# A change to a kernel

A Trainium2 kernel in raw Bass. Each change is traced through the code before it is run; then its result is given, and at the end why.

## The inputs

From the reference program:

~~~python
kernel_name = 'mk_early_fusion_d1_tok_img768_r4_8fd924'
~~~

The reference program's inputs, by name, type and shape:

~~~text
x: float32 [64, 96, 96, 3]
txt: float32 [64, 32, 192]
L0_tok_W: float32 [768, 192]
L0_tok_b: float32 [192]
L0_attn_Wq: float32 [192, 192]
L0_attn_Wk: float32 [192, 192]
L0_attn_Wv: float32 [192, 192]
L0_attn_Wo: float32 [192, 192]
L0_attn_proj: float32 [64, 16]
L0_ffn_in_weight: float32 [768, 192]
L0_ffn_in_bias: float32 [768]
L0_ffn_out_weight: float32 [768, 192]
~~~

## The kernel

This version passes the check below. Parts that the changes do not touch are left out, as marked.

~~~python
from contextlib import ExitStack
import numpy as np
import concourse.bass as bass
from concourse import mybir
from concourse.alu_op_type import AluOpType as ALU
F32 = mybir.dt.float32
F32R = mybir.dt.float32r
ACT = mybir.ActivationFunctionType
AX_X = mybir.AxisListType.X
P = 128
IMAGES, SIDE, CHANNELS, PATCH = 64, 96, 3, 16
GRID = SIDE // PATCH
PATCHES = GRID * GRID
TEXT = 32
SEQ = PATCHES + TEXT
DIM, HEADS = 192, 12
DH = DIM // HEADS
FEAT = 64
PATCH_DIM = PATCH * PATCH * CHANNELS
KC = PATCH_DIM // P
HID = 768
HC = HID // P
LN_EPS = 1e-5
KERNEL_EPS = 1e-4
REST = DIM - P
PAIRS = HEADS // 2
HALF = DIM // 2
VW = DH + 1
QUAD = 32
G = 4
GROUPS = IMAGES // G
GT = G * SEQ
EMB_TILES = IMAGES * PATCHES // P
SUB = 2
LOADS = 3
BODY = SUB * LOADS
ROUNDS = EMB_TILES // BODY
# ... lines 38 to 43 stand in the diff
    return max(value, 0) if isinstance(value, int) else value
class Weights:
    def __init__(self, nc, ctx):
        def sb(name, shape, dt=F32):
            return ctx.enter_context(nc.sbuf_tensor(name, shape, dt))
# ... lines 49 to 55 left out
        self.ident = sb("ident", [P, P])
        self.w1a_hi = sb("w1a_hi", [P, HID], F32R)
        self.w1a_lo = sb("w1a_lo", [P, HID], F32R)
        self.w1b_hi = sb("w1b_hi", [P, HID], F32R)
        self.w1b_lo = sb("w1b_lo", [P, HID], F32R)
        self.w2_parts = sb("w2_parts", [P, HC, 2, DIM], F32R)
        self.b1 = sb("b1_sb", [P, HC])
class Embedding:
    def __init__(self, nc, ctx, raw, acc, x_tiles, tok_w, tok_b, patches):
        def sb(name, shape, dt=F32):
            return ctx.enter_context(nc.sbuf_tensor(name, shape, dt))
        def sem(name):
            return ctx.enter_context(nc.semaphore(name))
        self.nc, self.raw, self.acc = nc, raw, acc
        self.x_tiles, self.tok_w, self.tok_b, self.patches = x_tiles, tok_w, tok_b, patches
        self.w_raw = sb("emb_w_raw", [P, KC, DIM])
        self.w_parts = sb("emb_w_parts", [P, KC, 2, DIM], F32R)
        self.bias = sb("emb_bias", [P, DIM])
        self.x_hi = sb("emb_x_hi", [P, RING, KC, P], F32R)
        self.x_lo = sb("emb_x_lo", [P, RING, KC, P], F32R)
        self.part = sb("emb_part", [P, RING, DIM])
# ... lines 77 to 85 left out
        self.stored = [sem(f"emb_stored{s}") for s in range(RING)]
    def sync_first(self, sp):
        def load(n):
            sp.dma_start(self.raw[n], self.x_tiles[n]).then_inc(self.loaded[n], 16)
# ... lines 90 to 94 left out
    def sync_tile(self, sp, r, u, more=True):
# ... lines 96 to 138 left out
    def tensor_tile(self, pe, r, u):
# ... lines 140 to 142 left out
        for c in range(KC):
# ... lines 144 to 146 left out
            last = self.nc.tensor.matmul(self.acc[s][:, 0:DIM], self.x_lo[:, s, c], self.w_parts[:, c, 0],
                                         start=False, stop=(c == KC - 1), skip_group_check=True)
        last.then_inc(self.mm_done, 1)
    def rounds(self, eng, tile, between=lambda: None):
        for u in range(BODY):
            tile(eng, 0, u)
        between()
# ... lines 154 to 160 stand in the diff
        def ps(name, shape):
            return ctx.enter_context(nc.psum_tensor(name, shape, F32))
        def sem(name):
            return ctx.enter_context(nc.semaphore(name))
        eps_tile = sb("eps_tile", [P, 1])
        pow_tile = sb("pow_tile", [SEQ, G])
        ln_eps = sb("ln_eps", [SEQ, G])
        h_in = sb("h_in", [SEQ, G, DIM])
        bn_st = sb("bn_st", [SEQ, G, 6])
        bn_mv = sb("bn_mv", [SEQ, G, 2])
        var_eps = sb("var_eps", [SEQ, G])
        rstd = sb("rstd", [SEQ, G])
        carrier = sb("carrier", [1, 1])
        xn = sb("xn", [SEQ, G, DIM])
        xt0 = sb("xt0", [P, 2, GT], F32R)
        xt1 = sb("xt1", [P, GT], F32R)
# ... lines 177 to 194 left out
        h_res = sb("h_res", [SEQ, G, DIM])
        h_out = sb("h_out", [SEQ, G, DIM])
        tr = [ps("tr0", [P, 512]), ps("tr1", [P, 512])]
        pj_banks = ps("pj", [P, 2, 512])
        pj = [pj_banks[:, 0], pj_banks[:, 1]]
        wide = ps("wide", [P, 4, 512])
        w0_raw, w1_raw, w1a_raw, w1b_raw = (kp_all[:, b] for b in range(G))
        w2_raw = qp[:].rearrange("p q t -> p (q t)")[:, 0:HC * DIM].rearrange("p (c n) -> p c n", c=HC)
        raw = [sb(f"emb_raw{n}", [P, KC, SUB * P])[:] for n in range(LOADS)]
# ... lines 204 to 207 left out
        const_pool = sem("const_pool")
# ... lines 209 to 213 left out
        ffn_weights = sem("ffn_weights")
        h_loaded = sem("h_loaded")
        stats = sem("stats")
        moments = sem("moments")
        var_ready = sem("var_ready")
        rstd_ready = sem("rstd_ready")
        xn_ready = sem("xn_ready")
        x_transposed = sem("x_transposed")
        xt_hi = sem("xt_hi")
        xt_lo = sem("xt_lo")
# ... lines 224 to 229 left out
        v_ready = sem("v_ready")
# ... lines 231 to 242 left out
        qp_exp = sem("qp_exp")
# ... lines 244 to 254 left out
        ot_lo = sem("ot_lo")
        wo_mm = sem("wo_mm")
# ... lines 257 to 268 stand in the diff
        def pipeline(eng, emit):
            def single(i):
                emit(i, i % 2, [0 <= i + d < GROUPS for d in (-2, -1, 0, 1, 2)])
            for i in range(LOOP_FROM):
                single(i)
# ... lines 274 to 280 stand in the diff
        def _(sp):
            def load_tokens(g, dst, done):
# ... lines 283 to 286 left out
            def load(g):
                sp.wait_ge(xn_ready, since(G * g))
                load_tokens(g, h_in, h_loaded)
# ... lines 290 to 295 stand in the diff
                for j in range(3):
                    for row in (0, 2):
# ... lines 298 to 326 left out
            for s in range(RING):
                sp.wait_ge(e.stored[s], 16 * EMB_TILES // RING)
            load_residual(0)
            def emit(i, par, exists):
                prev2, prev, cur, nxt, nxt2 = exists
# ... lines 332 to 349 stand in the diff
                nc.gpsimd.memset(v_aug[s][:], 1.0).then_inc(const_pool, 1)
            nc.gpsimd.memset(bounds[:], 0.0).then_inc(const_pool, 1)
            nc.gpsimd.memset(context[:], 0.0).then_inc(const_pool, 1)
# ... lines 353 to 388 left out
            def root(g):
                pool.wait_ge(moments, G * (g + 1))
                pool.wait_ge(xn_ready, since(G * g))
# ... lines 392 to 398 stand in the diff
                      (w2_raw, w.w2_parts[:, :, 0], w.w2_parts[:, :, 1]))
            for value, hi, lo in splits:
                chained(ffn_weights, nc.gpsimd.tensor_copy(hi, value))
                chained(ffn_weights, nc.gpsimd.tensor_tensor(lo, value, hi.bitcast(F32), ALU.subtract))
            root(1)
            def emit(i, par, exists):
# ... lines 405 to 410 stand in the diff
                        nc.gpsimd.tensor_tensor(kp[:, b], kp[:, b],
                                                eps_tile[0:SEQ].to_broadcast([SEQ, HEADS * FEAT]),
                                                ALU.add).then_inc(kp23_ready, 1)
                    for p in range(PAIRS):
                        pool.wait_ge(qp_exp, PAIRS * i + p + 1)
# ... lines 416 to 421 stand in the diff
                act.wait_ge(v_mm, since(G * g))
                act.wait_ge(x_transposed, 2 * g + 1)
                nc.scalar.activation(xt0[:, 0], pj[1][:, 0:GT], ACT.Copy).then_inc(xt_hi, 1)
                act.wait_ge(x_transposed, 2 * g + 2)
                nc.scalar.activation(xt1[0:REST], pj[0][0:REST, 0:GT], ACT.Copy).then_inc(xt_hi, 1)
# ... lines 427 to 465 left out
            def output_hi(g):
                act.wait_ge(wo_mm, since(G * g))
                act.wait_ge(o_transposed, 2 * g + 1)
                nc.scalar.activation(ot0[:, 0], pj[1][:, 0:GT], ACT.Copy).then_inc(ot_hi, 1)
                act.wait_ge(o_transposed, 2 * g + 2)
                nc.scalar.activation(ot1[0:REST], pj[0][0:REST, 0:GT], ACT.Copy).then_inc(ot_hi, 1)
            e.rounds(act, e.scalar_tile)
            for u in range(BODY):
                e.scalar_tile(act, ROUNDS - 1, u)
                if u == 2:
                    transposed_hi(0)
# ... lines 477 to 483 stand in the diff
                if prev:
                    copy_context(i - 1, 0)
                if cur:
                    for b in range(G):
# ... lines 488 to 493 stand in the diff
                    qk_parts(i + 1, 1 - par, range(4))
                if cur:
                    exp_k(i)
                    exp_q(i, (0, 1))
                if prev:
                    output_hi(i - 1)
# ... lines 500 to 505 stand in the diff
                dve.wait_ge(h_loaded, 32 * (g + 1))
                for b in range(G):
                    nc.vector.bn_stats(bn_st[:, b], h_in[:, b]).then_inc(stats, 1)
                dve.wait_ge(stats, G * (g + 1))
                nc.vector.memset(carrier[:], 0.0)
                for b in range(G):
                    nc.vector.bn_aggr(bn_mv[:, b], bn_st[:, b]).then_inc(moments, 1)
            def norm(g):
                dve.wait_ge(rstd_ready, g + 1)
                dve.wait_ge(x_transposed, since(2 * g))
                for b in range(G):
                    nc.vector.tensor_scalar(xn[:, b], h_in[:, b], bn_mv[:, b, 0:1], rstd[:, b:b + 1],
                                            ALU.subtract, ALU.mult).then_inc(xn_ready, 1)
            def transposed_lo(g):
                dve.wait_ge(xt_hi, 2 * g + 1)
                nc.vector.tensor_tensor(xt0[:, 1], pj[1][:, 0:GT], xt0[:, 0].bitcast(F32),
                                        ALU.subtract).then_inc(xt_lo, 1)
                dve.wait_ge(xt_hi, 2 * g + 2)
                nc.vector.tensor_tensor(xt1[REST:P], pj[0][0:REST, 0:GT], xt1[0:REST].bitcast(F32),
                                        ALU.subtract).then_inc(xt_lo, 1)
# ... lines 526 to 583 left out
            def output_lo(g):
                dve.wait_ge(wo_mm, since(G * g))
                dve.wait_ge(ot_hi, 2 * g + 1)
                nc.vector.tensor_tensor(ot0[:, 1], pj[1][:, 0:GT], ot0[:, 0].bitcast(F32),
                                        ALU.subtract).then_inc(ot_lo, 1)
# ... lines 589 to 600 stand in the diff
            take_moments(0)
            for u in range(BODY):
# ... lines 603 to 608 left out
                    qk_rests(0, (0, 1))
# ... lines 610 to 628 stand in the diff
                    qk_rests(i + 1, (0, 1))
                if cur:
                    bound_of_k(i)
                    bound_of_q(i)
                if nxt:
# ... lines 634 to 638 left out
                if nxt2:
# ... lines 640 to 646 stand in the diff
                pe.wait_ge(xn_ready, G * (g + 1))
                pe.wait_ge(v_ready, since(G * g))
                for cols, out in ((slice(0, P), pj[1]), (slice(P, DIM), pj[0][0:REST])):
                    for b in range(G):
                        last = nc.tensor.transpose(out[:, tok(b)], xn[:, b, cols], w.ident[0:SEQ, 0:SEQ])
                    last.then_inc(x_transposed, 1)
# ... lines 653 to 695 left out
            def transpose_o(g):
                pe.wait_ge(attn_ready, G * (g + 1))
                for cols, out in ((slice(0, P), pj[1]), (slice(P, DIM), pj[0][0:REST])):
                    for b in range(G):
                        last = nc.tensor.transpose(out[:, tok(b)], attn[:, b, cols], w.ident[0:SEQ, 0:SEQ])
                    last.then_inc(o_transposed, 1)
# ... lines 702 to 710 left out
            def diag_of(g, par):
                pe.wait_ge(maxed, 8 * g + 7)
                for c in range(4):
                    last = nc.tensor.matmul(wide[c * QUAD:(c + 1) * QUAD, 0, 0:GT], w.diag_w[:], qk_sq[par][:, c],
                                            start=True, stop=(c >= 2), skip_group_check=True)
                last.then_inc(diag_mm, 1)
            def transpose_bounds(g):
                pe.wait_ge(maxed, 8 * g + 8)
                for b in range(G):
                    nc.tensor.matmul(wide[0:2 * QUAD, 0, tok(b)], bounds[:, b, 0:2 * QUAD], w.ident[0:SEQ, 0:SEQ],
                                     start=False, stop=True, skip_group_check=True)
# ... lines 722 to 733 stand in the diff
                    if b == 0:
                        pe.wait_ge(nbk_ready, g + 1)
                    if b == 1:
                        pe.wait_ge(nbq_ready, g + 1)
# ... lines 738 to 744 stand in the diff
                    for a in range(2):
                        nc.tensor.matmul(banks[:, a], nb_k[:, tok(b)],
                                         w.sel[:, a * 3 * P:(a + 1) * 3 * P], start=True, stop=False,
                                         skip_group_check=True)
                        for j in range(3):
                            last = nc.tensor.matmul(banks[:, a, j * P:(j + 1) * P],
# ... lines 751 to 765 left out
            for u in range(BODY):
# ... lines 767 to 771 left out
                    pe.wait_ge(att_weights, 8)
# ... lines 773 to 779 stand in the diff
                    if prev:
# ... lines 781 to 789 stand in the diff
                    pe.wait_ge(stacked, 16 * 9 * (i + 1))
                    if prev2:
                        pe.wait_ge(res_ready, since(G * (i - 1)))
                    elif prev:
                        pe.wait_ge(qp_exp, since(PAIRS * i))
# ... lines 795 to 811 left out
                if cur:
# ... lines 813 to 818 stand in the diff
                if nxt:
# ... lines 820 to 829 left out
                    transpose_o(i - 1)
# ... lines 831 to 1070 stand in the diff
    a = {k: np.asarray(v) for k, v in inputs.items()}
# ... lines 1072 to 1074 left out
        "x_tiles": x,
# ... lines 1076 to 1093 left out
~~~

## The check

Each version is built for the chip and then run in the instruction-level simulator with its race detector on. The run must end, and the outputs must be finite and agree with the reference within bounds. A version can fail by a data race, a semaphore race, a deadlock, NaN or inf, wrong values, a read of memory that it has not written, or a refusal by the build. The simulator fills memory that was never written with NaN and refuses most reads of bytes that still belong to an earlier tile.

## Change 1, to the kernel above

~~~diff
--- before.py
+++ after.py
@@ -38,6 +38,7 @@
 RING = 3
 FT = 256
 F_ITERS = IMAGES * SEQ // FT
+TT = FT // P
 def split_passes(hi0, lo0, hi1, lo1, x_hi0, x_lo0, x_st1):
     return [(hi0, x_hi0), (lo0, x_hi0), (hi0, x_lo0), (hi1, x_st1), (lo1, x_st1[0:REST])]
 def since(value):
@@ -154,7 +155,217 @@
         with eng.Fori(1, ROUNDS - 1) as r:
             for u in range(BODY):
                 tile(eng, r, u)
-def attention_phase(nc, w, x_tiles, tok_w, tok_b, w_all, proj_t, w1_t, b1, w2, txt, patches, mixed):
+class FeedForward:
+    def __init__(self, nc, ctx, w, e, banks, mixed, mixed_stored, out):
+        def sb(name, shape, dt=F32):
+            return ctx.enter_context(nc.sbuf_tensor(name, shape, dt))
+        def sem(name):
+            return ctx.enter_context(nc.semaphore(name))
+        def cut(buffer, *sizes):
+            letters = " ".join("abcd"[:len(buffer.shape) - 1])
+            flat = buffer.rearrange(f"p {letters} -> p ({letters})")
+            ends = np.cumsum(sizes)
+            return [flat[:, int(end - size):int(end)] for size, end in zip(sizes, ends)]
+        def rows(piece):
+            return piece.rearrange("p (b d) -> p b d", b=TT)
+        self.nc, self.w, self.mixed_stored = nc, w, mixed_stored
+        row, wide_row = TT * DIM, HC * FT
+        h_in0, h_in1, xn = cut(e.raw[0], row, row, row)
+        h_res, part, h_out = cut(e.raw[1], row, row, row)
+        hid, = cut(e.raw[2], wide_row)
+        hid_hi, = cut(e.x_hi[:], wide_row)
+        hid_lo, = cut(e.x_lo[:], wide_row)
+        xt00, xt01, xt10, xt11 = cut(e.w_parts[:], 2 * FT, 2 * FT, FT, FT)
+        self.h_in = [rows(h_in0), rows(h_in1)]
+        self.xn = rows(xn)
+        self.xt0 = [x.rearrange("p (k t) -> p k t", k=2) for x in (xt00, xt01)]
+        self.xt1 = [xt10, xt11]
+        self.hid, self.hid_hi, self.hid_lo = (x.rearrange("p (c t) -> p c t", c=HC) for x in (hid, hid_hi, hid_lo))
+        self.h_res, self.part, self.h_out = rows(h_res), rows(part), rows(h_out)
+        self.pow_tile = sb("f_pow", [P, TT])
+        self.ln_eps = sb("f_ln_eps", [P, TT])
+        self.bn_st = sb("f_bn_st", [P, TT, 6])
+        self.bn_mv = [sb(f"f_bn_mv{s}", [P, TT, 2]) for s in range(2)]
+        self.var_eps = sb("f_var_eps", [P, TT])
+        self.rstd = sb("f_rstd", [P, TT])
+        self.carrier = sb("f_carrier", [1, 1])
+        self.tr, self.up, self.down = banks
+        self.const_pool = sem("f_const_pool")
+        self.h_loaded = sem("f_h_loaded")
+        self.stats = sem("f_stats")
+        self.moments = sem("f_moments")
+        self.var_ready = sem("f_var_ready")
+        self.rstd_ready = sem("f_rstd_ready")
+        self.xn_ready = sem("f_xn_ready")
+        self.x_transposed = sem("f_x_transposed")
+        self.xt_hi = sem("f_xt_hi")
+        self.xt_lo = sem("f_xt_lo")
+        self.up_mm = sem("f_up_mm")
+        self.gelu_done = sem("f_gelu_done")
+        self.hid_hi_ready = sem("f_hid_hi_ready")
+        self.hid_lo_ready = sem("f_hid_lo_ready")
+        self.down_mm = sem("f_down_mm")
+        self.res_loaded = sem("f_res_loaded")
+        self.part_ready = sem("f_part_ready")
+        self.res_ready = sem("f_res_ready")
+        self.stored = sem("f_stored")
+        self.rows_in = mixed.flatten_outer_dims()
+        self.rows_out = out.flatten_outer_dims()
+    def rows(self, dram, g):
+        return dram[bass.ds(g * FT, FT), :].rearrange("(a p) d -> p a d", p=P)
+    def pipeline(self, eng, cycle):
+        def single(i):
+            cycle(eng, i, i % 2, [0 <= i + d < F_ITERS for d in (-2, -1, 0, 1, 2)])
+        single(2)
+        with eng.Fori(3, F_ITERS - 3, 2) as i:
+            cycle(eng, i, 1, [True] * 5)
+            cycle(eng, i + 1, 0, [True] * 5)
+        for i in range(F_ITERS - 2, F_ITERS + 2):
+            single(i)
+    def load(self, sp, g, par):
+        if isinstance(g, int) and g < GROUPS:
+            sp.wait_ge(self.mixed_stored, 16 * (g + 1))
+        sp.wait_ge(self.xn_ready, since(TT * g))
+        sp.dma_start(self.h_in[par][:], self.rows(self.rows_in, g)).then_inc(self.h_loaded, 16)
+    def load_residual(self, sp, g):
+        sp.wait_ge(self.part_ready, since(TT * g))
+        sp.dma_start(self.h_res[:], self.rows(self.rows_in, g)).then_inc(self.res_loaded, 16)
+    def root(self, pool, g, par):
+        pool.wait_ge(self.moments, TT * (g + 1))
+        pool.wait_ge(self.xn_ready, since(TT * g))
+        self.nc.gpsimd.tensor_tensor(self.var_eps[:], self.bn_mv[par][:, :, 1], self.ln_eps[:],
+                                     ALU.add).then_inc(self.var_ready, 1)
+        pool.wait_ge(self.var_ready, g + 1)
+        self.nc.gpsimd.tensor_tensor(self.rstd[:], self.var_eps[:], self.pow_tile[:], ALU.pow).then_inc(self.rstd_ready, 1)
+    def transposed_hi(self, act, g, par):
+        act.wait_ge(self.up_mm, since(HC * (g - 1)))
+        act.wait_ge(self.x_transposed, 2 * g + 1)
+        self.nc.scalar.activation(self.xt0[par][:, 0], self.tr[0][:, 0:FT], ACT.Copy).then_inc(self.xt_hi, 1)
+        act.wait_ge(self.x_transposed, 2 * g + 2)
+        self.nc.scalar.activation(self.xt1[par][0:REST], self.tr[1][0:REST, 0:FT], ACT.Copy).then_inc(self.xt_hi, 1)
+    def take_moments(self, dve, g, par):
+        dve.wait_ge(self.h_loaded, 16 * (g + 1))
+        for b in range(TT):
+            self.nc.vector.bn_stats(self.bn_st[:, b], self.h_in[par][:, b]).then_inc(self.stats, 1)
+        dve.wait_ge(self.stats, TT * (g + 1))
+        self.nc.vector.memset(self.carrier[:], 0.0)
+        for b in range(TT):
+            self.nc.vector.bn_aggr(self.bn_mv[par][:, b], self.bn_st[:, b]).then_inc(self.moments, 1)
+    def norm(self, dve, g, par):
+        dve.wait_ge(self.rstd_ready, g + 1)
+        dve.wait_ge(self.x_transposed, since(2 * g))
+        for b in range(TT):
+            self.nc.vector.tensor_scalar(self.xn[:, b], self.h_in[par][:, b], self.bn_mv[par][:, b, 0:1],
+                                         self.rstd[:, b:b + 1], ALU.subtract, ALU.mult).then_inc(self.xn_ready, 1)
+    def transposed_lo(self, dve, g, par):
+        dve.wait_ge(self.xt_hi, 2 * g + 1)
+        self.nc.vector.tensor_tensor(self.xt0[par][:, 1], self.tr[0][:, 0:FT], self.xt0[par][:, 0].bitcast(F32),
+                                ALU.subtract).then_inc(self.xt_lo, 1)
+        dve.wait_ge(self.xt_hi, 2 * g + 2)
+        self.nc.vector.tensor_tensor(self.xt1[par][REST:P], self.tr[1][0:REST, 0:FT], self.xt1[par][0:REST].bitcast(F32),
+                                ALU.subtract).then_inc(self.xt_lo, 1)
+    def residual(self, dve, g, par):
+        dve.wait_ge(self.res_loaded, 16 * (g + 1))
+        dve.wait_ge(self.res_ready, since(TT * g))
+        dve.wait_ge(self.down_mm, HC * (g + 1))
+        for b in range(TT):
+            self.nc.vector.tensor_tensor(self.part[:, b], self.down[par][b][:, DIM:2 * DIM], self.h_res[:, b],
+                                    ALU.add).then_inc(self.part_ready, 1)
+        dve.wait_ge(self.part_ready, TT * (g + 1))
+        dve.wait_ge(self.stored, since(16 * g))
+        for b in range(TT):
+            self.nc.vector.tensor_tensor(self.h_out[:, b], self.down[par][b][:, 0:DIM], self.part[:, b],
+                                    ALU.add).then_inc(self.res_ready, 1)
+    def transpose_x(self, pe, g):
+        pe.wait_ge(self.xn_ready, TT * (g + 1))
+        pe.wait_ge(self.xt_lo, since(2 * g))
+        for cols, bank in ((slice(0, P), self.tr[0]), (slice(P, DIM), self.tr[1][0:REST])):
+            for b in range(TT):
+                last = self.nc.tensor.transpose(bank[:, b * P:(b + 1) * P], self.xn[:, b, cols], self.w.ident[:])
+            last.then_inc(self.x_transposed, 1)
+    def up_chunk(self, pe, g, par, c):
+        if c == 0:
+            pe.wait_ge(self.xt_lo, 2 * (g + 1))
+        pe.wait_ge(self.gelu_done, since(HC * g + c - 1))
+        pe.wait_ge(self.hid_hi_ready, since(HC * g + c - 1))
+        s = slice(c * P, (c + 1) * P)
+        ps5 = split_passes(self.w.w1a_hi[:, s], self.w.w1a_lo[:, s], self.w.w1b_hi[:, s], self.w.w1b_lo[0:REST, s],
+                           self.xt0[par][:, 0], self.xt0[par][:, 1], self.xt1[par][:])
+        for n, (wt, x) in enumerate(ps5):
+            last = self.nc.tensor.matmul(self.up[c % 2][:, 0:FT], wt, x, start=(n == 0), stop=(n == 4))
+        last.then_inc(self.up_mm, 1)
+    def down_chunk(self, pe, g, par, c):
+        if c == 0:
+            pe.wait_ge(self.res_ready, since(TT * (g - 1)))
+        pe.wait_ge(self.hid_lo_ready, HC * g + c + 1)
+        for b in range(TT):
+            t = slice(b * P, (b + 1) * P)
+            self.nc.tensor.matmul(self.down[par][b][:, 0:2 * DIM], self.hid_hi[:, c, t],
+                             self.w.w2_parts[:, c].rearrange("p k n -> p (k n)"),
+                             start=(c == 0), stop=False, skip_group_check=True)
+            last = self.nc.tensor.matmul(self.down[par][b][:, 0:DIM], self.hid_lo[:, c, t], self.w.w2_parts[:, c, 0],
+                                    start=False, stop=(c == HC - 1), skip_group_check=True)
+        last.then_inc(self.down_mm, 1)
+    def gelu(self, act, g, c, prev):
+        bank = self.up[c % 2][:, 0:FT]
+        act.wait_ge(self.up_mm, HC * g + c + 1)
+        if prev:
+            act.wait_ge(self.hid_lo_ready, HC * (g - 1) + c + 1)
+        self.nc.scalar.activation(self.hid[:, c], bank, ACT.Gelu, bias=self.w.b1[:, c:c + 1]
+                                  ).then_inc(self.gelu_done, 1)
+        if prev:
+            act.wait_ge(self.down_mm, HC * (g - 1) + c + 1)
+        self.nc.scalar.activation(self.hid_hi[:, c], bank, ACT.Gelu, bias=self.w.b1[:, c:c + 1]
+                                  ).then_inc(self.hid_hi_ready, 1)
+    def hidden_lo(self, dve, g, c, prev):
+        dve.wait_ge(self.hid_hi_ready, HC * g + c + 1)
+        if prev:
+            dve.wait_ge(self.down_mm, HC * (g - 1) + c + 1)
+        self.nc.vector.tensor_tensor(self.hid_lo[:, c], self.hid[:, c], self.hid_hi[:, c].bitcast(F32),
+                                     ALU.subtract).then_inc(self.hid_lo_ready, 1)
+    def sync_cycle(self, sp, i, par, exists):
+        prev2, prev, cur, nxt, nxt2 = exists
+        if nxt2:
+            self.load(sp, i + 2, par)
+        if prev:
+            self.load_residual(sp, i - 1)
+        if prev2:
+            sp.wait_ge(self.res_ready, TT * (i - 1))
+            sp.dma_start(self.rows(self.rows_out, i - 2), self.h_out[:]).then_inc(self.stored, 16)
+    def gpsimd_cycle(self, pool, i, par, exists):
+        prev2, prev, cur, nxt, nxt2 = exists
+        if nxt2:
+            self.root(pool, i + 2, par)
+    def scalar_cycle(self, act, i, par, exists):
+        prev2, prev, cur, nxt, nxt2 = exists
+        if cur:
+            for c in range(HC):
+                self.gelu(act, i, c, prev)
+                if c == 2 and nxt:
+                    self.transposed_hi(act, i + 1, 1 - par)
+    def vector_cycle(self, dve, i, par, exists):
+        prev2, prev, cur, nxt, nxt2 = exists
+        if nxt:
+            self.norm(dve, i + 1, 1 - par)
+        if prev2:
+            self.residual(dve, i - 2, par)
+        if cur:
+            for c in range(HC):
+                self.hidden_lo(dve, i, c, prev)
+                if c == 2 and nxt:
+                    self.transposed_lo(dve, i + 1, 1 - par)
+                if c == 3 and nxt2:
+                    self.take_moments(dve, i + 2, par)
+    def tensor_cycle(self, pe, i, par, exists):
+        prev2, prev, cur, nxt, nxt2 = exists
+        for c in range(HC):
+            if cur:
+                self.up_chunk(pe, i, par, c)
+            if prev:
+                self.down_chunk(pe, i - 1, 1 - par, c)
+            if c == 2 and nxt:
+                self.transpose_x(pe, i + 1)
+def all_phases(nc, w, x_tiles, tok_w, tok_b, w_all, proj_t, w1_t, b1, w2, txt, patches, mixed, out):
     with ExitStack() as ctx:
         def sb(name, shape, dt=F32):
             return ctx.enter_context(nc.sbuf_tensor(name, shape, dt))
@@ -257,12 +468,16 @@
         res_loaded = sem("res_loaded")
         res_ready = sem("res_ready")
         h_stored = sem("h_stored")
+        f = FeedForward(nc, ctx, w, e, (pj, [wide[:, 0], wide[:, 1]], [tr, [wide[:, 2], wide[:, 3]]]),
+                        mixed, h_stored, out)
         block = ctx.enter_context(nc.Block())
         def tok(b):
             return slice(b * SEQ, (b + 1) * SEQ)
         def passes(c0, c1, x0, x1, t):
             return split_passes(w.w0_hi[:, c0:c1], w.w0_lo[:, c0:c1], w.w1_hi[:, c0:c1], w.w1_lo[0:REST, c0:c1],
                                 x0[:, 0, t], x0[:, 1, t], x1[:, t])
+        OUTPUT_BANKS = (2, 3, 0, 1)
+        LAST_OUTPUT_BANKS = (2, 3, 2, 3)
         def feature_banks(b):
             return (wide[0:SEQ, 2:4], wide[0:SEQ, 0:2], pj_banks[0:SEQ], wide[0:SEQ, 2:4])[b][:, :, 0:3 * P]
         LOOP_FROM, LOOP_TO = 3, GROUPS - 3
@@ -274,7 +489,7 @@
             with eng.Fori(LOOP_FROM, LOOP_TO - 1, 2) as i:
                 emit(i, LOOP_FROM % 2, [True] * 5)
                 emit(i + 1, (LOOP_FROM + 1) % 2, [True] * 5)
-            for i in range(LOOP_TO, GROUPS + 2):
+            for i in range(LOOP_TO, GROUPS):
                 single(i)
         patch_rows = patches.rearrange("(b n) d -> b n d", n=PATCHES)
         @block.sync
@@ -290,6 +505,9 @@
             def load_residual(g):
                 sp.wait_ge(res_ready, since(G * g))
                 load_tokens(g, h_res, res_loaded)
+            def store(g):
+                sp.wait_ge(res_ready, G * (g + 1))
+                sp.dma_start(mixed[bass.ds(g * G, G)].rearrange("b s d -> s b d"), h_out[:]).then_inc(h_stored, 16)
             def stack_up(g, par):
                 sp.wait_ge(fq_mm, since(PAIRS * (g - 1)))
                 sp.wait_ge(qk_hi_ready, 4 * (g + 1))
@@ -332,18 +550,27 @@
                 if nxt2:
                     load(i + 2)
                 if prev2:
-                    sp.wait_ge(res_ready, since(G * (i - 1)))
-                    sp.dma_start(mixed[bass.ds((i - 2) * G, G)].rearrange("b s d -> s b d"), h_out[:]
-                                 ).then_inc(h_stored, 16)
-                    if prev:
-                        load_residual(i - 1)
+                    store(i - 2)
+                    load_residual(i - 1)
                 if nxt:
                     stack_up(i + 1, 1 - par)
             pipeline(sp, emit)
+            f.load(sp, 0, 0)
+            f.load(sp, 1, 1)
+            f.load_residual(sp, 0)
+            store(GROUPS - 2)
+            load_residual(GROUPS - 1)
+            f.load(sp, 2, 0)
+            f.load(sp, 3, 1)
+            store(GROUPS - 1)
             sp.wait_ge(h_stored, 16 * GROUPS)
+            f.pipeline(sp, f.sync_cycle)
+            sp.wait_ge(f.stored, 16 * F_ITERS)
         @block.gpsimd
         def _(pool):
             nc.gpsimd.memset(pow_tile[:], -0.5).then_inc(const_pool, 1)
+            nc.gpsimd.memset(f.pow_tile[:], -0.5).then_inc(const_pool, 1)
+            nc.gpsimd.memset(f.ln_eps[:], LN_EPS).then_inc(const_pool, 1)
             nc.gpsimd.memset(ln_eps[:], LN_EPS).then_inc(const_pool, 1)
             nc.gpsimd.memset(eps_tile[:], KERNEL_EPS).then_inc(const_pool, 1)
             for s in range(2):
@@ -392,7 +619,7 @@
                 nc.gpsimd.tensor_tensor(var_eps[:], bn_mv[:, :, 1], ln_eps[:], ALU.add).then_inc(var_ready, 1)
                 pool.wait_ge(var_ready, g + 1)
                 nc.gpsimd.tensor_tensor(rstd[:], var_eps[:], pow_tile[:], ALU.pow).then_inc(rstd_ready, 1)
-            pool.wait_ge(const_pool, 7)
+            pool.wait_ge(const_pool, 9)
             root(0)
             pool.wait_ge(ffn_raw_in, 16 * 5)
             splits = ((w1a_raw, w.w1a_hi[:], w.w1a_lo[:]), (w1b_raw, w.w1b_hi[:], w.w1b_lo[:]),
@@ -405,6 +632,8 @@
                 prev2, prev, cur, nxt, nxt2 = exists
                 if nxt2:
                     root(i + 2)
+                elif not nxt:
+                    f.root(pool, 0, 0)
                 if cur:
                     for b in (2, 3):
                         pool.wait_ge(kp_exp, G * i + b + 1)
@@ -416,6 +645,9 @@
                         nc.gpsimd.tensor_tensor(qp[:, p], qp[:, p], eps_tile[:].to_broadcast([P, GT]),
                                                 ALU.add).then_inc(qp_ready, 1)
             pipeline(pool, emit)
+            for g in (1, 2, 3):
+                f.root(pool, g, g % 2)
+            f.pipeline(pool, f.gpsimd_cycle)
         @block.scalar
         def _(act):
             def transposed_hi(g):
@@ -477,7 +709,7 @@
                 if u == 4:
                     qk_parts(0, 0, (0, 1))
             qk_parts(0, 0, (2, 3))
-            act.wait_ge(const_pool, 7)
+            act.wait_ge(const_pool, 9)
             act.wait_ge(ffn_weights, 6)
             def emit(i, par, exists):
                 prev2, prev, cur, nxt, nxt2 = exists
@@ -488,6 +720,8 @@
                         copy_values(i, par, b)
                 if nxt:
                     transposed_hi(i + 1)
+                elif cur:
+                    f.transposed_hi(act, 0, 0)
                 if prev:
                     copy_context(i - 1, 1)
                 if nxt:
@@ -500,6 +734,22 @@
                 if cur:
                     exp_q(i, (2, 3, 4, 5))
             pipeline(act, emit)
+            g = GROUPS - 1
+            f.gelu(act, 0, 0, False)
+            copy_context(g, 0)
+            f.gelu(act, 0, 1, False)
+            f.gelu(act, 0, 2, False)
+            copy_context(g, 1)
+            f.gelu(act, 0, 3, False)
+            f.transposed_hi(act, 1, 1)
+            f.gelu(act, 0, 4, False)
+            f.gelu(act, 0, 5, False)
+            output_hi(g)
+            for c in range(HC):
+                f.gelu(act, 1, c, True)
+                if c == 3:
+                    f.transposed_hi(act, 2, 0)
+            f.pipeline(act, f.scalar_cycle)
         @block.vector
         def _(dve):
             def take_moments(g):
@@ -589,12 +839,12 @@
                 dve.wait_ge(ot_hi, 2 * g + 2)
                 nc.vector.tensor_tensor(ot1[REST:P], pj[0][0:REST, 0:GT], ot1[0:REST].bitcast(F32),
                                         ALU.subtract).then_inc(ot_lo, 1)
-            def residual(g):
+            def residual(g, banks):
                 dve.wait_ge(res_loaded, 32 * (g + 1))
                 dve.wait_ge(h_stored, since(16 * g))
                 for b in range(G):
                     dve.wait_ge(wo_mm, G * g + b + 1)
-                    nc.vector.tensor_tensor(h_out[:, b], wide[0:SEQ, (b + 2) % 4, 0:DIM], h_res[:, b],
+                    nc.vector.tensor_tensor(h_out[:, b], wide[0:SEQ, banks[b], 0:DIM], h_res[:, b],
                                             ALU.add).then_inc(res_ready, 1)
             e.vector_first(dve)
             e.rounds(dve, e.vector_tile)
@@ -610,19 +860,23 @@
             qk_rests(0, (2, 3))
             e.vector_finish(dve, ROUNDS - 1, BODY - 1)
             take_moments(1)
-            dve.wait_ge(const_pool, 7)
+            dve.wait_ge(const_pool, 9)
             def emit(i, par, exists):
                 prev2, prev, cur, nxt, nxt2 = exists
                 if nxt:
                     norm(i + 1)
+                elif cur:
+                    f.take_moments(dve, 0, 0)
                 if prev2:
-                    residual(i - 2)
+                    residual(i - 2, OUTPUT_BANKS)
                 if cur:
                     maxima(i, 0)
                     maxima(i, 1)
                     maxima(i, 2)
                 if nxt:
                     transposed_lo(i + 1)
+                elif cur:
+                    f.norm(dve, 0, 0)
                 if cur:
                     maxima(i, 3)
                 if nxt:
@@ -640,7 +894,31 @@
                     take_moments(i + 2)
                 if prev:
                     output_lo(i - 1)
+                if not nxt:
+                    f.transposed_lo(dve, 0, 0)
+                    f.take_moments(dve, 1, 1)
             pipeline(dve, emit)
+            g = GROUPS - 1
+            f.norm(dve, 1, 1)
+            f.hidden_lo(dve, 0, 0, False)
+            residual(g - 1, LAST_OUTPUT_BANKS)
+            for c in (1, 2, 3):
+                f.hidden_lo(dve, 0, c, False)
+            f.transposed_lo(dve, 1, 1)
+            f.take_moments(dve, 2, 0)
+            divide(g)
+            f.hidden_lo(dve, 0, 4, False)
+            f.hidden_lo(dve, 0, 5, False)
+            output_lo(g)
+            f.norm(dve, 2, 0)
+            for c in range(HC):
+                f.hidden_lo(dve, 1, c, True)
+                if c == 1:
+                    residual(g, LAST_OUTPUT_BANKS)
+                if c == 3:
+                    f.transposed_lo(dve, 2, 0)
+                    f.take_moments(dve, 3, 1)
+            f.pipeline(dve, f.vector_cycle)
         @block.tensor
         def _(pe):
             def transpose_x(g):
@@ -722,12 +1000,12 @@
                     last = nc.tensor.matmul(wide[2 * QUAD:P, 1, tok(b)], bounds[:, b, 2 * QUAD:P],
                                             w.ident[0:SEQ, 0:SEQ], start=True, stop=True)
                 last.then_inc(bounds_tr, 1)
-            def output(g, b):
+            def output(g, b, bank):
                 if b == 0:
                     pe.wait_ge(ot_lo, 2 * (g + 1))
                 ps5 = passes(3 * DIM, 4 * DIM, ot0, ot1, tok(b))
                 for n, (wt, x) in enumerate(ps5):
-                    last = nc.tensor.matmul(wide[0:SEQ, (b + 2) % 4, 0:DIM], x, wt, start=(n == 0), stop=(n == 4))
+                    last = nc.tensor.matmul(wide[0:SEQ, bank, 0:DIM], x, wt, start=(n == 0), stop=(n == 4))
                 last.then_inc(wo_mm, 1)
             def features_k(g, par, nxt):
                 for b in range(G):
@@ -738,7 +1016,7 @@
                     if b == 2 and nxt:
                         pe.wait_ge(qk_lo_ready, 4 * (g + 2))
                     if b == 2 and not nxt:
-                        pe.wait_ge(v_ready, G * (g + 1))
+                        pe.wait_ge(f.xt_lo, 2)
                     if b == 3:
                         pe.wait_ge(kp_exp, G * g + 1)
                     banks = feature_banks(b)
@@ -773,7 +1051,7 @@
                 if 2 <= u <= 4:
                     project_qk(0, ((0, 1), (2,), (3,))[u - 2])
             pe.wait_ge(e.out_done, EMB_TILES)
-            pe.wait_ge(const_pool, 7)
+            pe.wait_ge(const_pool, 9)
             def emit(i, par, exists):
                 prev2, prev, cur, nxt, nxt2 = exists
                 for n in range(2):
@@ -781,9 +1059,8 @@
                         context_of(i - 1, 1 - par, n)
                     if prev2:
                         for b in (2 * n, 2 * n + 1):
-                            if prev:
-                                pe.wait_ge(qp_exp, since(PAIRS * (i - 1) + b + 3))
-                            output(i - 2, b)
+                            pe.wait_ge(qp_exp, since(PAIRS * (i - 1) + b + 3))
+                            output(i - 2, b, OUTPUT_BANKS[b])
                 if cur:
                     values(i, 0)
                     values(i, 1)
@@ -813,6 +1090,9 @@
                     dash(i, par, 3)
                 if nxt:
                     project_qk(i + 1, (0, 1))
+                elif cur:
+                    pe.wait_ge(v_ready, G * GROUPS)
+                    f.transpose_x(pe, 0)
                 if cur:
                     diag_of(i, par)
                     transpose_bounds(i)
@@ -831,240 +1111,49 @@
                 if cur:
                     features_q(i, par, (2, 3, 4, 5))
             pipeline(pe, emit)
-def ffn_phase(nc, w, mixed, out):
-    TT = FT // P
-    with ExitStack() as ctx:
-        def sb(name, shape, dt=F32):
-            return ctx.enter_context(nc.sbuf_tensor(name, shape, dt))
-        def ps(name, shape):
-            return ctx.enter_context(nc.psum_tensor(name, shape, F32))
-        def sem(name):
-            return ctx.enter_context(nc.semaphore(name))
-        pow_tile = sb("f_pow", [P, TT])
-        ln_eps = sb("f_ln_eps", [P, TT])
-        h_in = [sb(f"f_h_in{s}", [P, TT, DIM]) for s in range(2)]
-        bn_st = sb("f_bn_st", [P, TT, 6])
-        bn_mv = [sb(f"f_bn_mv{s}", [P, TT, 2]) for s in range(2)]
-        var_eps = sb("f_var_eps", [P, TT])
-        rstd = sb("f_rstd", [P, TT])
-        carrier = sb("f_carrier", [1, 1])
-        xn = sb("f_xn", [P, TT, DIM])
-        xt0 = [sb(f"f_xt0_{s}", [P, 2, FT], F32R) for s in range(2)]
-        xt1 = [sb(f"f_xt1_{s}", [P, FT], F32R) for s in range(2)]
-        hid = sb("f_hid", [P, HC, FT])
-        hid_hi = sb("f_hid_hi", [P, HC, FT], F32R)
-        hid_lo = sb("f_hid_lo", [P, HC, FT], F32R)
-        h_res = sb("f_h_res", [P, TT, DIM])
-        part = sb("f_part", [P, TT, DIM])
-        h_out = sb("f_h_out", [P, TT, DIM])
-        tr = [ps("f_tr0", [P, 512]), ps("f_tr1", [P, 512])]
-        up = [ps("f_up0", [P, 512]), ps("f_up1", [P, 512])]
-        down = [[ps(f"f_down{s}{b}", [P, 512]) for b in range(TT)] for s in range(2)]
-        const_pool = sem("f_const_pool")
-        h_loaded = sem("f_h_loaded")
-        stats = sem("f_stats")
-        moments = sem("f_moments")
-        var_ready = sem("f_var_ready")
-        rstd_ready = sem("f_rstd_ready")
-        xn_ready = sem("f_xn_ready")
-        x_transposed = sem("f_x_transposed")
-        xt_hi = sem("f_xt_hi")
-        xt_lo = sem("f_xt_lo")
-        up_mm = sem("f_up_mm")
-        gelu_done = sem("f_gelu_done")
-        hid_hi_ready = sem("f_hid_hi_ready")
-        hid_lo_ready = sem("f_hid_lo_ready")
-        down_mm = sem("f_down_mm")
-        res_loaded = sem("f_res_loaded")
-        part_ready = sem("f_part_ready")
-        res_ready = sem("f_res_ready")
-        stored = sem("f_stored")
-        block = ctx.enter_context(nc.Block())
-        rows_in = mixed.flatten_outer_dims()
-        rows_out = out.flatten_outer_dims()
-        def tile_rows(rows, g):
-            return rows[bass.ds(g * FT, FT), :].rearrange("(a p) d -> p a d", p=P)
-        LOOP_FROM, LOOP_TO = 3, F_ITERS - 2
-        def pipeline(eng, emit):
-            def single(i):
-                emit(i, i % 2, [0 <= i + d < F_ITERS for d in (-2, -1, 0, 1, 2)])
-            for i in range(LOOP_FROM):
-                single(i)
-            with eng.Fori(LOOP_FROM, LOOP_TO - 1, 2) as i:
-                emit(i, LOOP_FROM % 2, [True] * 5)
-                emit(i + 1, (LOOP_FROM + 1) % 2, [True] * 5)
-            for i in range(LOOP_TO, F_ITERS + 2):
-                single(i)
-        @block.sync
-        def _(sp):
-            def load(g, par):
-                sp.wait_ge(xn_ready, since(TT * g))
-                sp.dma_start(h_in[par][:], tile_rows(rows_in, g)).then_inc(h_loaded, 16)
-            def load_residual(g):
-                sp.wait_ge(part_ready, since(TT * g))
-                sp.dma_start(h_res[:], tile_rows(rows_in, g)).then_inc(res_loaded, 16)
-            load(0, 0)
-            load(1, 1)
-            load_residual(0)
-            def emit(i, par, exists):
-                prev2, prev, cur, nxt, nxt2 = exists
-                if nxt2:
-                    load(i + 2, par)
-                if prev2:
-                    if prev:
-                        load_residual(i - 1)
-                    sp.wait_ge(res_ready, since(TT * (i - 1)))
-                    sp.dma_start(tile_rows(rows_out, i - 2), h_out[:]).then_inc(stored, 16)
-            pipeline(sp, emit)
-            sp.wait_ge(stored, 16 * F_ITERS)
-        @block.gpsimd
-        def _(pool):
-            nc.gpsimd.memset(pow_tile[:], -0.5).then_inc(const_pool, 1)
-            nc.gpsimd.memset(ln_eps[:], LN_EPS).then_inc(const_pool, 1)
-            pool.wait_ge(const_pool, 2)
-            def root(g, par):
-                pool.wait_ge(moments, TT * (g + 1))
-                pool.wait_ge(xn_ready, since(TT * g))
-                nc.gpsimd.tensor_tensor(var_eps[:], bn_mv[par][:, :, 1], ln_eps[:], ALU.add).then_inc(var_ready, 1)
-                pool.wait_ge(var_ready, g + 1)
-                nc.gpsimd.tensor_tensor(rstd[:], var_eps[:], pow_tile[:], ALU.pow).then_inc(rstd_ready, 1)
-            root(0, 0)
-            root(1, 1)
-            def emit(i, par, exists):
-                prev2, prev, cur, nxt, nxt2 = exists
-                if nxt2:
-                    root(i + 2, par)
-            pipeline(pool, emit)
-        @block.scalar
-        def _(act):
-            def transposed_hi(g, par):
-                act.wait_ge(up_mm, since(HC * (g - 1)))
-                act.wait_ge(x_transposed, 2 * g + 1)
-                nc.scalar.activation(xt0[par][:, 0], tr[0][:, 0:FT], ACT.Copy).then_inc(xt_hi, 1)
-                act.wait_ge(x_transposed, 2 * g + 2)
-                nc.scalar.activation(xt1[par][0:REST], tr[1][0:REST, 0:FT], ACT.Copy).then_inc(xt_hi, 1)
-            transposed_hi(0, 0)
-            def emit(i, par, exists):
-                prev2, prev, cur, nxt, nxt2 = exists
-                if not cur:
-                    return
-                for c in range(HC):
-                    act.wait_ge(up_mm, HC * i + c + 1)
-                    act.wait_ge(hid_lo_ready, since(HC * (i - 1) + c + 1 if prev else 0))
-                    nc.scalar.activation(hid[:, c], up[c % 2][:, 0:FT], ACT.Gelu,
-                                         bias=w.b1[:, c:c + 1]).then_inc(gelu_done, 1)
-                    act.wait_ge(down_mm, since(HC * (i - 1) + c + 1 if prev else 0))
-                    nc.scalar.activation(hid_hi[:, c], up[c % 2][:, 0:FT], ACT.Gelu,
-                                         bias=w.b1[:, c:c + 1]).then_inc(hid_hi_ready, 1)
-                    if c == 2 and nxt:
-                        transposed_hi(i + 1, 1 - par)
-            pipeline(act, emit)
-        @block.vector
-        def _(dve):
-            def take_moments(g, par):
-                dve.wait_ge(h_loaded, 16 * (g + 1))
-                for b in range(TT):
-                    nc.vector.bn_stats(bn_st[:, b], h_in[par][:, b]).then_inc(stats, 1)
-                dve.wait_ge(stats, TT * (g + 1))
-                nc.vector.memset(carrier[:], 0.0)
-                for b in range(TT):
-                    nc.vector.bn_aggr(bn_mv[par][:, b], bn_st[:, b]).then_inc(moments, 1)
-            def norm(g, par):
-                dve.wait_ge(rstd_ready, g + 1)
-                dve.wait_ge(x_transposed, since(2 * g))
-                for b in range(TT):
-                    nc.vector.tensor_scalar(xn[:, b], h_in[par][:, b], bn_mv[par][:, b, 0:1], rstd[:, b:b + 1],
-                                            ALU.subtract, ALU.mult).then_inc(xn_ready, 1)
-            def transposed_lo(g, par):
-                dve.wait_ge(xt_hi, 2 * g + 1)
-                nc.vector.tensor_tensor(xt0[par][:, 1], tr[0][:, 0:FT], xt0[par][:, 0].bitcast(F32),
-                                        ALU.subtract).then_inc(xt_lo, 1)
-                dve.wait_ge(xt_hi, 2 * g + 2)
-                nc.vector.tensor_tensor(xt1[par][REST:P], tr[1][0:REST, 0:FT], xt1[par][0:REST].bitcast(F32),
-                                        ALU.subtract).then_inc(xt_lo, 1)
-            def residual(g, par):
-                dve.wait_ge(res_loaded, 16 * (g + 1))
-                dve.wait_ge(res_ready, since(TT * g))
-                dve.wait_ge(down_mm, HC * (g + 1))
-                for b in range(TT):
-                    nc.vector.tensor_tensor(part[:, b], down[par][b][:, DIM:2 * DIM], h_res[:, b],
-                                            ALU.add).then_inc(part_ready, 1)
-                dve.wait_ge(part_ready, TT * (g + 1))
-                dve.wait_ge(stored, since(16 * g))
-                for b in range(TT):
-                    nc.vector.tensor_tensor(h_out[:, b], down[par][b][:, 0:DIM], part[:, b],
-                                            ALU.add).then_inc(res_ready, 1)
-            take_moments(0, 0)
-            norm(0, 0)
-            take_moments(1, 1)
-            transposed_lo(0, 0)
-            def emit(i, par, exists):
-                prev2, prev, cur, nxt, nxt2 = exists
-                if nxt:
-                    norm(i + 1, 1 - par)
-                if prev2:
-                    residual(i - 2, par)
-                if cur:
-                    for c in range(HC):
-                        dve.wait_ge(hid_hi_ready, HC * i + c + 1)
-                        dve.wait_ge(down_mm, since(HC * (i - 1) + c + 1 if prev else 0))
-                        nc.vector.tensor_tensor(hid_lo[:, c], hid[:, c], hid_hi[:, c].bitcast(F32),
-                                                ALU.subtract).then_inc(hid_lo_ready, 1)
-                        if c == 2 and nxt:
-                            transposed_lo(i + 1, 1 - par)
-                        if c == 3 and nxt2:
-                            take_moments(i + 2, par)
-            pipeline(dve, emit)
-        @block.tensor
-        def _(pe):
-            def transpose_x(g):
-                pe.wait_ge(xn_ready, TT * (g + 1))
-                pe.wait_ge(xt_lo, since(2 * g))
-                for cols, bank in ((slice(0, P), tr[0]), (slice(P, DIM), tr[1][0:REST])):
-                    for b in range(TT):
-                        last = nc.tensor.transpose(bank[:, b * P:(b + 1) * P], xn[:, b, cols], w.ident[:])
-                    last.then_inc(x_transposed, 1)
-            def up_chunk(g, par, c):
-                if c == 0:
-                    pe.wait_ge(xt_lo, 2 * (g + 1))
-                pe.wait_ge(gelu_done, since(HC * g + c - 1))
-                pe.wait_ge(hid_hi_ready, since(HC * g + c - 1))
-                s = slice(c * P, (c + 1) * P)
-                ps5 = split_passes(w.w1a_hi[:, s], w.w1a_lo[:, s], w.w1b_hi[:, s], w.w1b_lo[0:REST, s],
-                                   xt0[par][:, 0], xt0[par][:, 1], xt1[par][:])
-                for n, (wt, x) in enumerate(ps5):
-                    last = nc.tensor.matmul(up[c % 2][:, 0:FT], wt, x, start=(n == 0), stop=(n == 4))
-                last.then_inc(up_mm, 1)
-            def down_chunk(g, par, c):
-                if c == 0:
-                    pe.wait_ge(res_ready, since(TT * (g - 1)))
-                pe.wait_ge(hid_lo_ready, HC * g + c + 1)
-                for b in range(TT):
-                    t = slice(b * P, (b + 1) * P)
-                    nc.tensor.matmul(down[par][b][:, 0:2 * DIM], hid_hi[:, c, t],
-                                     w.w2_parts[:, c].rearrange("p k n -> p (k n)"),
-                                     start=(c == 0), stop=False, skip_group_check=True)
-                    last = nc.tensor.matmul(down[par][b][:, 0:DIM], hid_lo[:, c, t], w.w2_parts[:, c, 0],
-                                            start=False, stop=(c == HC - 1), skip_group_check=True)
-                last.then_inc(down_mm, 1)
-            transpose_x(0)
-            def emit(i, par, exists):
-                prev2, prev, cur, nxt, nxt2 = exists
-                for c in range(HC):
-                    if cur:
-                        up_chunk(i, par, c)
-                    if prev:
-                        down_chunk(i - 1, 1 - par, c)
-                    if c == 2 and nxt:
-                        transpose_x(i + 1)
-            pipeline(pe, emit)
+            g, par = GROUPS - 1, (GROUPS - 1) % 2
+            pe.wait_ge(ffn_weights, 6)
+            pe.wait_ge(qp_exp, PAIRS * GROUPS)
+            f.up_chunk(pe, 0, 0, 0)
+            context_of(g, par, 0)
+            f.up_chunk(pe, 0, 0, 1)
+            output(g - 1, 0, 2)
+            output(g - 1, 1, 3)
+            context_of(g, par, 1)
+            f.up_chunk(pe, 0, 0, 2)
+            for b in (2, 3):
+                pe.wait_ge(res_ready, G * (g - 1) + b - 1)
+                output(g - 1, b, b)
+            context_of(g, par, 2)
+            f.up_chunk(pe, 0, 0, 3)
+            context_of(g, par, 3)
+            pe.wait_ge(ot_lo, 2 * g)
+            f.transpose_x(pe, 1)
+            for b in range(G):
+                attend(g, b)
+            f.up_chunk(pe, 0, 0, 4)
+            f.up_chunk(pe, 0, 0, 5)
+            pe.wait_ge(f.xt_lo, 4)
+            transpose_o(g)
+            for c in range(HC):
+                f.up_chunk(pe, 1, 1, c)
+                f.down_chunk(pe, 0, 0, c)
+                if c == 1:
+                    for b in range(G):
+                        if b < 2:
+                            pe.wait_ge(res_ready, G * (g - 1) + b + 3)
+                        else:
+                            pe.wait_ge(res_ready, G * g + b - 1)
+                        output(g, b, 2 + b % 2)
+                if c == 3:
+                    f.transpose_x(pe, 2)
+            f.pipeline(pe, f.tensor_cycle)
 def build_program(nc, x_tiles, txt, tok_w, tok_b, w_all, proj_t, w1_t, b1, w2, out):
     patches = nc.dram_tensor("patches", (IMAGES * PATCHES, DIM), F32, kind="Internal").ap()
     mixed = nc.dram_tensor("mixed", (IMAGES, SEQ, DIM), F32, kind="Internal").ap()
     with ExitStack() as ctx:
         w = Weights(nc, ctx)
-        attention_phase(nc, w, x_tiles, tok_w, tok_b, w_all, proj_t, w1_t, b1, w2, txt, patches, mixed)
-        ffn_phase(nc, w, mixed, out)
+        all_phases(nc, w, x_tiles, tok_w, tok_b, w_all, proj_t, w1_t, b1, w2, txt, patches, mixed, out)
 def kernel(**inputs):
     import concourse.bacc as bacc
     from concourse.bass_utils import run_bass_kernel_spmd
~~~

### Trace

1. Hunks in order.
- `TT = FT // P` is 2.
- `FeedForward` replaces `ffn_phase`. Its big buffers are cut from `e.raw`, `e.x_hi`, `e.x_lo` and `e.w_parts`. It adds small `f_*` tiles and 19 semaphores, and takes its PSUM banks from `pj`, `wide` and `tr`.
- `all_phases` builds `f`. The output bank tuples are new. The attention pipeline now ends at `GROUPS` instead of `GROUPS + 2`.
- Sync: `store(g)` is new. The tail has FFN loads, the last two stores and the FFN pipeline.
- Pool: two more memsets, `const_pool` 7 becomes 9, and `f.root` is called for 0 to 3.
- Scalar: `f.transposed_hi(act, 0, 0)` in the last cycle, then a mixed tail.
- Vector: `f.take_moments(dve, 0, 0)`, `f.norm`, `f.transposed_lo` and `f.take_moments(dve, 1, 1)` in the last cycle, then a mixed tail. `residual` takes banks.
- Tensor: `output` takes a bank, `features_k` waits on `f.xt_lo`, `f.transpose_x(pe, 0)` is in the last cycle, then a mixed tail.
- `build_program` makes one call.

2. Sizes of the cuts. Each `e.raw[n]` holds KC*SUB*P = 6*2*128 = 1536 elements, and three rows of TT*DIM = 384 take 1152. `hid` takes HC*FT = 6*256 = 1536, an exact fit. `e.x_hi` has 3*6*128 = 2304 against 1536. `e.w_parts` has 6*2*192 = 2304 against 512+512+256+256 = 1536. The F32R pieces receive F32R data (`xt0`, `hid_hi`), and the F32 pieces receive DMA or Vector data. Every cut fits its buffer. SBUF shrinks relative to a sum of both phases, so no space total is needed.

3. PSUM banks. `tr` is 2, `pj` 2 and `wide` 4, eight in all. `down` is `[tr, [wide 2, wide 3]]` and `up` is `wide` 0 and 1. A matmul of `0:2 * DIM` writes 384 fp32 columns, which fits one 2 KiB bank. The operands are legal in form.

4. Constants. The old threshold was 7 and two memsets increment `const_pool` in addition, making 9. Pool, Scalar, Vector and Tensor all wait for 9. That agrees.

5. DRAM rows. Does `f.load(g)` wait for enough stores? Group g of attention covers rows 272g to 272g+271, and FFN tile g covers rows 256g to 256g+255. The last row, 256g+255, is below 272(g+1), so g+1 stores suffice, and `sp.wait_ge(self.mixed_stored, 16 * (g + 1))` asks for exactly that. Does the shared semaphore mix increments of two stores in flight? `residual` has `dve.wait_ge(h_stored, since(16 * g))` before it produces group g, and `store(g)` waits for `G * (g + 1)` of `res_ready`. Store g is therefore issued only after store g-1 has fully landed, and the count is exact.

6. Pipeline trips. GROUPS = 64/4 = 16, LOOP_FROM = 3 and LOOP_TO = 13. Singles are 0, 1, 2. The loop starts at i = 3, 5, 7, 9, 11 and covers 3 to 12. Then come singles 13, 14, 15. At i = 15, `exists` for 13, 14, 15, 16, 17 is True, True, True, False, False. So `prev2`, `prev` and `cur` hold, while `nxt` and `nxt2` do not. This is the first cycle in which FFN work enters.

7. A middle trip, i = 8. Vector runs `norm(9)`, then `residual(6, OUTPUT_BANKS)`, bringing `res_ready` to 28. Sync runs `load(10)`, `store(6)` waiting for 4*7 = 28, `load_residual(7)`, `stack_up(9)`. The store wait is met by the residual of the same cycle, and nothing on Vector ahead of that residual needs something Sync issues behind the store. It moves.

8. The last trip, i = 15, on Vector. The order is:
- `elif cur: f.take_moments(dve, 0, 0)`, whose first line is `dve.wait_ge(self.h_loaded, 16 * (g + 1))`, so `f_h_loaded` >= 16;
- then `residual(i - 2, OUTPUT_BANKS)`, group 13, which raises `res_ready` from 52 to 56.

Who increments `f_h_loaded`? Only `FeedForward.load`, through `.then_inc(self.h_loaded, 16)`. It is called on Sync only, first at `f.load(sp, 0, 0)` after `pipeline(sp, emit)`.

9. The same trip on Sync. `nxt2` is False, so no load. `prev2` is True, so `store(i - 2)` is `store(13)`: `sp.wait_ge(res_ready, G * (g + 1))` with g = 13 is `res_ready` >= 56. Then come `load_residual(14)`, the end of the pipeline, and only then `f.load(sp, 0, 0)`.

10. Can `res_ready` be 56 before Vector's emit(15)? `res_ready` is incremented only in `residual`, G = 4 per group. emit(14) ran `residual(12)`, so 13 groups are done and the value is 52. The four missing increments are in `residual(13)`, behind `f.take_moments(dve, 0, 0)` on Vector. Each engine runs its own instruction stream in order, and a wait holds what follows it on that stream. Thus Vector waits for a DMA that Sync has not issued, and Sync waits for increments that Vector has not reached. The cycle closes.

11. Could an unseen line break it? The Sync cycle from `load(i + 2)` through `stack_up` and the tail is printed in the diff, and so is the start of Vector's `emit`. An `f.load` in the left-out Sync lines before the pipeline would double the first load; the printed tail issues `f.load(sp, 0, 0)` once, and nothing suggests another. The old version had no such loop, since emit(15) on Vector began directly with `residual(13)`.

12. Does another engine fail earlier? Pool at i = 15 runs `f.root(pool, 0, 0)`, which waits for `f_moments` >= 2 and also stalls. Scalar waits in `f.transposed_hi` for `f_x_transposed` >= 1. Tensor's `output(13, b, OUTPUT_BANKS[b])` uses the same banks as `(b + 2) % 4` and the same `qp_exp` wait. It then goes on through work that needs no FFN data until it lacks an input. The FFN writes into `e.raw` and the shared banks have not begun by then, so the aliasing cannot race before the stop.

13. Remaining places, briefly. In the tail, `output(g - 1, 2, 2)` waits for `res_ready` >= 61 - 4 + 0: G*(14)+2-1 = 57, that is `residual(14)` b = 0, which reads bank 2. That is the right reader. `output(15, 0, 2)` waits for 4*14+3 = 59, the read of b = 2. These are sound but never reached.

14. Weighing. The stall of steps 8 to 10 holds on every schedule, because both waits sit in fixed program order and the counts, 52 against 56 and 0 against 16, are exact. No earlier race or build fault was found. The forecast is a deadlock in the last attention cycle between Vector and Sync.

Verdict before the run: it deadlocks (chance of passing: 3 in 100).

### Result

The version deadlocked.

~~~text
DeadlockException: Deadlock detected!
simulate(): machine quiescent with 47 timeline(s) still parked — deadlock:
  core 0 I-1432: parked on SemWait { wait: SyncWait { sync_type: semaphore, id: 134, ant_name: Some("v_mm"), wait_mode: sem_ge_imm, wait_value: Some(63), wait_reg: None }, receive_overhead_ns: 8 }
  core 0 I-2742: parked on SemWait { wait: SyncWait { sync_type: semaphore, id: 166, ant_name: Some("f_h_loaded"), wait_mode: sem_ge_imm, wait_value: Some(16), wait_reg: None }, receive_overhead_ns: 7 }
  core 0 I-348: parked on SemWait { wait: SyncWait { sync_type: semaphore, id: 163, ant_name: Some("res_ready"), wait_mode: sem_ge_imm, wait_value: Some(56), wait_reg: None }, receive_overhead_ns: 0 }
  core 0 I-5491: parked on SemWait { wait: SyncWait { sync_type: semaphore, id: 163, ant_name: Some("res_ready"), wait_mode: sem_ge_imm, wait_value: Some(56), wait_reg: None }, receive_overhead_ns: 29 }
[cut]
~~~

## Trying a fix

Steps 8 to 10 found it: f_h_loaded 16 is Vector's park, one res_ready 56 Sync's. Load 0 must precede store(13). The same slip: features_k waits for f.xt_lo 2, but f.transposed_lo(dve, 0, 0) follows output_lo(14), which needs Scalar's output_hi(14), behind exp_k(15).

~~~diff
--- before.py
+++ after.py
@@ -550,4 +550,6 @@
                 if nxt2:
                     load(i + 2)
+                elif not nxt:
+                    f.load(sp, 0, 0)
                 if prev2:
                     store(i - 2)
@@ -556,5 +558,4 @@
                     stack_up(i + 1, 1 - par)
             pipeline(sp, emit)
-            f.load(sp, 0, 0)
             f.load(sp, 1, 1)
             f.load_residual(sp, 0)
@@ -885,4 +886,6 @@
                     bound_of_k(i)
                     bound_of_q(i)
+                if not nxt:
+                    f.transposed_lo(dve, 0, 0)
                 if nxt:
                     qk_rests(i + 1, (2, 3))
@@ -896,5 +899,4 @@
                     output_lo(i - 1)
                 if not nxt:
-                    f.transposed_lo(dve, 0, 0)
                     f.take_moments(dve, 1, 1)
             pipeline(dve, emit)
~~~

Load 0 needs only the long-finished store 0, so Vector reaches residual(13). f.transposed_lo now runs before output_lo(14), and f.transpose_x(pe, 0) stands ahead of features_k, so f.xt_lo reaches 2. Counts and space stay the same. The risk is in left-out lines of the last cycle, which likely place attend and divide later, and in the mixed tail, never yet reached, where a hidden race over a shared bank may show. Chance of passing: 66 in 100.

The patched version passed the check.

The patched version passed, so the counts of both moved calls hold in the check; it was not run on a chip. It cures the printed cycle and gives up no part of the change. Load 0 and `f.transposed_lo` only stand earlier in their streams. The second cycle was never run alone, so that move is not proven necessary: it rests on a guess that `exp_k(15)`, left out, waits for `features_k`. No printed line asks for a further repair.

## Why change 1 failed

A wait placed ahead of work on one engine must be met by an instruction that does not need that work. The rule comes from the code and the big-picture page of the Trainium skill: each engine has its own instruction stream, and they meet only through semaphores. Before the change Vector's last full cycle began with `residual(13)`, and `features_k` waited there for `v_ready`, which needs no FFN result. A chip would hang too.

The trace in hindsight. The forecast of a deadlock was right. Steps 8 to 10 decided it. Step 12 is false on Scalar: "Scalar waits in `f.transposed_hi` for `f_x_transposed` >= 1". `copy_values(i, par, b)` stands earlier in that cycle, and the parked wait for `v_mm` >= 63 = 4*15 + 3 is likely inside it. Step 12 also has Tensor run on "until it lacks an input"; its printed wait for `res_ready` >= 56 is likely the second one in the message. The trace never followed `pe.wait_ge(f.xt_lo, 2)` back through Vector and Scalar, so it missed the likely second cycle. Step 2 compares SBUF with a sum of both phases, which the old version never held: each phase had its own `ExitStack`, closed before the next began. Step 2 is also false where it says that the F32 pieces receive DMA or Vector data: `hid`, cut from `e.raw[2]`, is written by `self.nc.scalar.activation` in `gelu`. Neither point touches the verdict. The patched version bears out step 13 in that its tail ran to the end and passed.

To carry over. When a wait is added or moved in an engine's stream, as when work of a next phase enters the last cycle of a software pipeline, find for each such wait the instruction that meets it, and check that this one does not stand behind a wait on work that the new or moved wait holds back, directly or through other engines. Repeat this for every engine after the first cycle is found.
